# A change to a kernel

A Trainium2 kernel in raw Bass. Each change is traced through the code before it is run; then its result is given, and at the end why.

## The inputs

The reference program's inputs, by name, type and shape:

~~~text
L0_attn_x: float32 [16, 256, 128]
L0_attn_Wq: float32 [128, 128]
L0_attn_Wk: float32 [128, 128]
L0_attn_Wv: float32 [128, 128]
L0_attn_Wp: float32 [128, 128]
L0_attn_bp: float32 [128]
L0_attn_conv_w: float32 [128, 3]
L0_attn_conv_b: float32 [128]
L0_ffn_router_w: float32 [128, 8]
L0_ffn_router_b: float32 [8]
L0_ffn_gate_w: float32 [8, 128, 344]
L0_ffn_up_w: float32 [8, 128, 344]
L0_ffn_down_w: float32 [8, 344, 128]
L0_ffn_sh_gate_w: float32 [128, 344]
L0_ffn_sh_up_w: float32 [128, 344]
L0_ffn_sh_down_w: float32 [344, 128]
~~~

## The kernel

This version passes the check below. Parts that the changes do not touch are left out, as marked.

~~~python
from contextlib import ExitStack
import numpy as np
import concourse.bass as bass
from concourse import mybir
F32 = mybir.dt.float32
F32R = mybir.dt.float32r
I32 = mybir.dt.int32
ALU = mybir.AluOpType
ACT = mybir.ActivationFunctionType
AX = mybir.AxisListType
P = 128
BY_ACT = [0, 1, 4, 5]
NORM_VAR = 3
class Turn:
    def __init__(self, n, k, r, least):
        self.n, self.k, self.r, self.least = n, k, r, least
    def past(self, depth):
        if isinstance(self.n, int):
            return self.n >= depth
        assert self.least >= depth
        return True
def pipeline(eng, total, lag, ring, step, between=None, loop=True, peeled=1):
    def at(s, r, k, least):
        def turn(d):
            if isinstance(s, int):
                n = s - d
                return Turn(n, n % ring, n // ring, n) if 0 <= n < total else None
            return Turn(s - d, (k - d) % ring, r + (k - d) // ring, least - d)
        return turn
    for s in range(peeled * ring if loop else total):
        step(at(s, 0, s % ring, s))
        if between and s == 0:
            between()
    if loop:
        with eng.Fori(peeled, total // ring) as r:
            for k in range(ring):
                step(at(r * ring + k, r, k, peeled * ring + k))
    for s in range(total, total + lag):
        step(at(s, 0, s % ring, s))
class Chain:
    def __init__(self, eng, sem, start=0, hold=None):
        self.eng, self.sem, self.n, self.hold = eng, sem, start, hold
    def link(self, ins):
        self.n = self.n + 1
        ins.then_inc(self.sem, 1)
        self.eng.wait_ge(self.sem, self.n)
        if self.hold is not None:
            self.eng.sem_inc(self.hold, 1)
def build(nc, x, wqT, wkvT, wpT, bp, conv_w, conv_b, router_w, router_b,
          gate_w, up_w, down_w, sh_gate_w, sh_up_w, sh_down_w, out, slots, pair_out):
    B, S, D = x.shape
    NT = B * S // P
    G = 4
    NG = NT // G
    GT = G * P
    BG = GT // S
    TB = S // P
    HEADS = 16
    HD = D // HEADS
    E, _, F = gate_w.shape
    FC = [P, P, F - 2 * P]
    NC = len(FC)
    TILES = NT * 2 + E
    REC = D + 4
    LOW, ROW, HIGH = slice(0, 2 + D), slice(2, 2 + D), slice(2, REC)
    GU = 2 * F
    WCOLS = 2 * GU + NC * 2 * P
    TOK = NT * P
    EPS = 1e-5
    assert D == P and len(FC) == 3 and 0 < FC[2] <= P and TILES % 8 == 0
    with ExitStack() as ctx:
        def sb(name, shape, dt=F32):
            return ctx.enter_context(nc.sbuf_tensor(name, shape, dt))
        def sem(name):
            return ctx.enter_context(nc.semaphore(name))
        acc = sb("acc", [P, NT, D])
        rec = sb("rec", [P, NT, REC])
        xT = sb("xT", [P, NT * P])
        W = sb("W", [P, E + 1, WCOLS], F32R)
        stage = sb("stage", [P, 2, GU + NC * P])
        split = sb("split", [P, 8192], F32R)
        work = sb("work", [P, 8392])
        ident = sb("ident", [P, P])
        head_rows = sb("head_rows", [P, HEADS])
        head_block = sb("head_block", [P, HEADS, HD])
        before = sb("before", [P, P])
# ... lines 87 to 100 left out
        tile_ends = sb("tile_ends", [P, 2, TILES])
        tile_expert = sb("tile_expert", [P, TILES], I32)
        slot_lo = sb("slot_lo", [P, NT], I32)
        slot_hi = sb("slot_hi", [P, NT], I32)
        tile_no = sb("tile_no", [P, TILES])
        mv = sb("mv", [P, NT, 2])
        small = sb("small", [P, 14, NT])
        cols = sb("cols", [P, 6, E])
# ... lines 109 to 112 left out
        def area(base):
            at = [0]
            def take(*shape):
                n = int(np.prod(shape))
                v = base[:, at[0]:at[0] + n]
                at[0] += n
                if len(shape) == 2:
                    return v.rearrange("p (a b) -> p a b", a=shape[0])
                return v
            return take
        take = area(work)
# ... lines 124 to 134 left out
        take = area(work[:, routing_at:])
        L = take(NT, E)
        ex = take(NT, E)
        first = take(NT, E)
# ... lines 139 to 145 left out
        stats = work[:, routing_at:routing_at + NT * 6].rearrange("p (t s) -> p t s", s=6)
        take = area(work)
        silu_s = take(2, GT)
        h_s = take(2, GT)
        y_s = take(G, D)
        take = area(work)
        FP = NC * P
        silu_e = take(2, F)
        h_e = take(2, FP)
        y_half = take(2, D)
        y_buf = take(4, D)
        xs = stage[:, :, :].rearrange("p a b -> p (a b)")[:, 0:8 * REC].rearrange("p (t w) -> p t w", w=REC)
        take = area(split)
        xh_s = take(2, GT)
        xl_s = take(2, GT)
        hh_s = take(2 * NC, GT)
        hl_s = take(2 * NC, GT)
        take = area(split)
        xh_e = take(2, D)
        xl_e = take(2, D)
        hh_e = take(2, FP)
        hl_e = take(2, FP)
        def w_gu(e, part, which):
            a = part * GU + which * F
            return W[:, e, a:a + F]
        def w_down(e):
            return W[:, e, 2 * GU:WCOLS].rearrange("p (c w) -> p c w", c=NC)
        PS = ctx.enter_context(nc.psum_tensor("PS", [P, 8, 512], F32))
        kv_psum = PS[:, 1:3, :].rearrange("p b (t w) -> p (b t) w", w=2 * D)
        consts_in = sem("consts_in")
        x_in = [sem(f"x_in{j}") for j in range(NG)]
# ... lines 177 to 185 left out
        ln_step = sem("ln_step")
        std_ready = sem("std_ready")
        xn_ready = sem("xn_ready")
        bias_added = sem("bias_added")
        xT_mm = sem("xT_mm")
        xT_out = sem("xT_out")
        logits_mm = sem("logits_mm")
        rt_step = sem("rt_step")
        tile_step = sem("tile_step")
        shifted = sem("shifted")
        exp_ready = sem("exp_ready")
# ... lines 197 to 199 left out
        tiles_ready = sem("tiles_ready")
# ... lines 201 to 212 left out
        num_mm = sem("num_mm")
# ... lines 214 to 220 left out
        proj_mm = sem("proj_mm")
        proj_added = sem("proj_added")
# ... lines 223 to 232 left out
        sh_added = sem("sh_added")
# ... lines 234 to 236 left out
        ex_xh = sem("ex_xh")
# ... lines 238 to 242 left out
        ex_hh = sem("ex_hh")
# ... lines 244 to 261 left out
        N_CONST = 8
        @block.sync
        def _(sp):
            for g in range(NG):
                sp.dma_start(acc[:, G * g:G * g + G, :], x_rows[:, G * g:G * g + G, :]).then_inc(x_in[g], 16)
            def load_weights(gate, up, down, k):
                sp.dma_start(stage[:, k, 0:F], gate).then_inc(stage_in[k], 16)
                sp.dma_start(stage[:, k, F:GU], up).then_inc(stage_in[k], 16)
                d = stage[:, k, GU:].rearrange("p (c w) -> p c w", c=NC)
                sp.dma_start(d[:, 0:2, :], down[0:2 * P, :].rearrange("(c p) w -> p c w", p=P)).then_inc(stage_in[k], 16)
                sp.dma_start(d[0:FC[2], 2, :], down[2 * P:F, :]).then_inc(stage_in[k], 16)
            sp.wait_ge(stage_clear, 1)
            load_weights(sh_gate_w, sh_up_w, sh_down_w, 0)
            load_weights(gate_w[0], up_w[0], down_w[0], 1)
            sp.wait_ge(pad_ready, 1)
            sp.dma_start(slot_rows, pad[:, :].unsqueeze(1).to_broadcast([P, TILES, REC])).then_inc(slots_cleared, 16)
            for e in range(1, E):
                sp.wait_ge(w_split, e)
                load_weights(gate_w[e], up_w[e], down_w[e], (e + 1) % 2)
            sp.wait_ge(w_split, E + 1)
            sp.wait_ge(spread, 16 * 2 * NT)
            def xs_load(turn):
                t = turn(0)
                if t.past(2):
                    sp.wait_ge(ex_xT_mm, 4 * t.n - 4)
                    sp.sem_inc(sp_loads, 1)
                    sp.wait_ge(meta_ready, t.n - 1)
                    sp.sem_inc(sp_loads, 1)
                sp.dma_start(xs[:, 4 * t.k:4 * t.k + 4, :],
                             slot_rows[:, bass.ds(t.n * 4, 4), :]).then_inc(xs_in[t.k], 16)
            pipeline(sp, TILES // 4, 0, 2, xs_load)
            for j in range(4):
                sp.wait_ge(y_sent[j], 16 * TILES // 4)
            pair = pair_out.rearrange("(t p) d -> p t d", p=P)
            Q = NT // 4
            for j in range(4):
                sp.dma_start(xT[:, j * Q * P:(j + 1) * Q * P].rearrange("p (t d) -> p t d", d=D),
                             pair[:, j * Q:(j + 1) * Q, :]).then_inc(pair_in[j], 16)
                sp.dma_start(rec[:, j * Q:(j + 1) * Q, ROW],
                             pair[:, NT + j * Q:NT + (j + 1) * Q, :]).then_inc(pair_in[j], 16)
            for j in range(4):
                sp.wait_ge(fin_ready, j + 1)
                sp.dma_start(out_rows[:, j * Q:(j + 1) * Q, :], acc[:, j * Q:(j + 1) * Q, :]).then_inc(stored, 16)
            sp.wait_ge(stored, 64)
        @block.gpsimd
        def _(pool):
# ... lines 308 to 338 left out
            for n in range(E + 1):
                if n == 4:
                    pool.wait_ge(consts_in, 16 * N_CONST)
                    pool.wait_ge(xn_ready, NG)
                    pool.tensor_tensor(acc[:, :, :], acc[:, :, :], bpb[:, :].unsqueeze(1).to_broadcast([P, NT, D]),
                                       ALU.add).then_inc(bias_added, 1)
# ... lines 345 to 347 left out
                if n in BY_ACT:
                    pool.wait_ge(w_high_act, BY_ACT.index(n) + 1)
                else:
                    pool.tensor_copy(W[:, e, 0:GU], stage[:, k, 0:GU])
# ... lines 352 to 354 left out
                pool.tensor_tensor(W[:, e, GU:2 * GU], stage[:, k, 0:GU], W[:, e, 0:GU].bitcast(F32), ALU.subtract)
                pool.tensor_tensor(d[:, :, P:2 * P], d_in, d[:, :, 0:P].bitcast(F32), ALU.subtract).then_inc(w_split, 1)
            pool.wait_ge(routed, 1)
            pool.wait_ge(slots_cleared, 16)
            for t in range(NT):
                for at, part in ((slot_lo, LOW), (slot_hi, HIGH)):
                    pool.indirect_dma_start(out=slots.rearrange("n (a b) -> (n a) b", b=2), out_offset=bass.IndirectOffsetOnAxis(ap=at[:, t:t + 1], axis=0),
                                            in_=rec[:, t, part], in_offset=None).then_inc(spread, 16)
            def slot_data(t):
                pool.wait_ge(xs_in[t.k], 16 * (t.r + 1))
                if t.past(2):
                    for j in range(4):
                        pool.wait_ge(y_sent[j], 16 * (t.n - 1))
                        pool.sem_inc(sends, 1)
                c = Chain(pool, meta_step, t.n * 4, hold=sends)
                four = slice(4 * t.k, 4 * t.k + 4)
                m4 = xs[:, four, :]
                place, none = meta[:, 2 * t.k, :], meta[:, 2 * t.k + 1, :]
                pool.tensor_tensor(wslot[:, four], m4[:, :, 1], m4[:, :, REC - 1], ALU.add)
                c.link(pool.tensor_tensor(place, m4[:, :, 0], m4[:, :, REC - 2], ALU.add))
                c.link(pool.tensor_single_scalar(none, place, float(2 * TOK), ALU.is_ge))
                c.link(pool.tensor_tensor(none, none, slot_id[:, bass.ds(t.n * 4, 4)], ALU.mult))
                c.link(pool.tensor_tensor(place, place, none, ALU.add))
                pool.tensor_copy(dest[:, four], place).then_inc(meta_ready, 1)
# ... lines 379 to 395 left out
        def _(pe):
            pe.wait_ge(masks_ready, 1)
            pe.wait_ge(consts_in, 16 * N_CONST)
            def norm_step(turn):
                if t := turn(0):
                    pe.wait_ge(xn_ready, t.n + 1)
                    if t.past(2):
                        pe.wait_ge(xT_out, t.n - 1)
                    for j in range(G):
                        m = nc.tensor.transpose(PS[:, t.k, j * P:(j + 1) * P], rec[:, t.n * G + j, ROW], ident[:, :])
                    m.then_inc(xT_mm, 1)
                if t := turn(1):
                    pe.wait_ge(xT_out, t.n + 1)
                    for j in range(t.n * G, t.n * G + G):
                        m = nc.tensor.matmul(PS[:, 4, j * E:(j + 1) * E], xT[:, j * P:(j + 1) * P], router_sb[:, :],
                                             start=True, stop=True)
                    m.then_inc(logits_mm, 1)
            pipeline(pe, NG, 1, 2, norm_step, loop=False)
            def count_tokens():
                pe.wait_ge(chosen_ready, 1)
                m = chosen.rearrange("p t e -> p (t e)")
                nc.tensor.matmul(PS[:, 6, 0:NT * E], before[:, :], m, start=True, stop=True)
                nc.tensor.matmul(PS[:, 6, NT * E:2 * NT * E], ones[:, :], m, start=True, stop=True).then_inc(counts_mm, 1)
            def attention_step(turn):
                if t := turn(0):
                    pe.wait_ge(xr_in[t.k], 16 * (t.r + 1))
                    if t.past(1):
                        pe.wait_ge(q_ready, t.n)
                    nc.tensor.matmul(PS[:, 0, :], wq_sb[:, :], xr[:, t.k, :], start=True, stop=True).then_inc(q_mm, 1)
                    if t.past(1):
                        pe.wait_ge(k_ready, t.n)
                    for j in range(G):
                        m = nc.tensor.matmul(PS[:, 1 + j // 2, (j % 2) * 2 * D:(j % 2 + 1) * 2 * D],
                                             xr[:, t.k, j * P:(j + 1) * P], wkv_sb[:, :], start=True, stop=True)
                    m.then_inc(kv_mm, 1)
                if t := turn(1):
                    pe.wait_ge(k_ready, t.n + 1)
                    pe.wait_ge(v_act, t.n + 1)
                    if t.past(1):
                        pe.wait_ge(kvm_ready, t.n)
                    for j in range(G):
                        b, i = j // TB, j % TB
                        m = nc.tensor.matmul(PS[:, 3, b * (D + 1):(b + 1) * (D + 1)], kb[:, t.k * G + j, :],
                                             vb[:, t.k * G + j, :], start=(i == 0), stop=(i == TB - 1))
                    m.then_inc(state_mm, 1)
                if t := turn(2):
                    pe.wait_ge(attn_ready, t.n + 1)
                    if t.past(1):
                        pe.wait_ge(at_ready, t.n)
                    for j in range(G):
                        m = nc.tensor.transpose(PS[:, 6, j * P:(j + 1) * P], attn[:, j, :], ident[:, :])
                    m.then_inc(atT_mm, 1)
                if t := turn(1):
                    pe.wait_ge(kvm_ready, t.n + 1)
                    pe.wait_ge(q_ready, t.n + 1)
                    if t.past(1):
                        pe.wait_ge(attn_ready, t.n)
                    for j in range(G):
                        w = D + HEADS
                        m = nc.tensor.matmul(PS[:, 4 + j // 2, (j % 2) * w:(j % 2 + 1) * w],
                                             qT[:, t.k, j * P:(j + 1) * P], kvm[:, t.k * BG + j // TB, :],
                                             start=True, stop=True)
                    m.then_inc(num_mm, 1)
                if t := turn(2):
                    pe.wait_ge(at_ready, t.n + 1)
                    if t.past(1):
                        pe.wait_ge(proj_added, t.n)
                    for j in range(G):
                        m = nc.tensor.matmul(PS[:, 7, j * D:(j + 1) * D], atT[:, t.k, j * P:(j + 1) * P], wp_sb[:, :],
                                             start=True, stop=True)
                    m.then_inc(proj_mm, 1)
            pipeline(pe, NG, 2, 2, attention_step, between=count_tokens, peeled=2)
            pe.wait_ge(w_split, 1)
            def products(out_ap, left, right):
                (lh, ll), (rh, rl) = left, right
                nc.tensor.matmul(out_ap, lh, rh, start=True, stop=False)
                nc.tensor.matmul(out_ap, lh, rl, start=False, stop=False)
                return nc.tensor.matmul(out_ap, ll, rh, start=False, stop=True)
            def shared_step(turn):
                gu, y = turn(1), turn(2)
                for c in range(NC):
                    if gu:
                        par = (gu.k + c) % 2
                        if c == 0:
                            pe.wait_ge(sh_xl, gu.n + 1)
                        if gu.past(1) or c >= 2:
                            pe.wait_ge(sh_h, gu.n * NC + c - 1)
                        for which in range(2):
                            a = which * F + c * P
                            m = products(PS[0:FC[c], 2 * which + par, :],
                                         (W[:, E, a:a + FC[c]], W[:, E, GU + a:GU + a + FC[c]]),
                                         (xh_s[:, gu.k, :], xl_s[:, gu.k, :]))
                        m.then_inc(sh_gu_mm, 1)
                    if c == NC - 1 and y:
                        pe.wait_ge(sh_hl, y.n * NC + NC)
                        if y.past(2):
                            pe.wait_ge(sh_added, y.n - 1)
                        for j in range(G):
                            m = down(PS[:, 4 + 2 * y.k + j // 2, (j % 2) * 2 * P:(j % 2 + 1) * 2 * P], w_down(E),
                                     lambda c, h, j=j: (hh_s, hl_s)[h][0:FC[c], y.k * NC + c, j * P:(j + 1) * P])
                        m.then_inc(sh_y_mm, 1)
            def down(out_ap, wd, hidden):
                for c in range(NC):
                    nc.tensor.matmul(out_ap, hidden(c, 0), wd[0:FC[c], c, :], start=(c == 0), stop=False)
                    m = nc.tensor.matmul(out_ap[:, 0:D], hidden(c, 1), wd[0:FC[c], c, 0:P],
                                         start=False, stop=(c == NC - 1))
                return m
            pipeline(pe, NG, 2, 2, shared_step, peeled=2)
            pe.wait_ge(tiles_ready, 1)
            pe.wait_ge(w_split, E + 1)
            pe.wait_ge(h_clear, 1)
            def experts_of(first):
                return list(nc.values_load_multi_w_load_instructions(
                    tile_expert[0:1, bass.ds(first, 4)], engines=(mybir.EngineType.PE,), min_val=0, max_val=E - 1,
                    skip_runtime_bounds_check_because="a count of seven comparisons")[1])
            known = {}
            def expert_step(turn):
                if t := turn(1):
                    if t.k == 7:
                        known.update(enumerate(experts_of(t.n - 3), 4))
                    if t.k % 4 == 0:
                        known.update(enumerate(experts_of(t.n), t.k))
                if t := turn(0):
                    pe.wait_ge(xs_in[t.k // 4], 16 * (t.r + 1))
                    if t.past(1):
                        pe.wait_ge(ex_xl, t.n)
                    nc.tensor.transpose(PS[:, 6, 0:P], xs[:, t.k, ROW],
                                        ident[:, :]).then_inc(ex_xT_mm, 1)
                if t := turn(1):
                    w = W[:, bass.ds(known[t.k], 1), 0:2 * GU].rearrange("p e w -> p (e w)")
                    pe.wait_ge(ex_xl, t.n + 1)
                    if t.past(2):
                        pe.wait_ge(ex_h, t.n - 1)
                    p = t.k % 2
                    g, u = PS[:, p, 0:F], PS[:, 2 + p, 0:F]
                    nc.tensor.matmul(g, xh_e[:, p, :], w[:, 0:F], start=True, stop=False)
                    nc.tensor.matmul(g, xh_e[:, p, :], w[:, GU:GU + F], start=False, stop=False)
                    nc.tensor.matmul(u, xh_e[:, p, :], w[:, F:GU], start=True, stop=False)
                    nc.tensor.matmul(u, xh_e[:, p, :], w[:, GU + F:2 * GU], start=False, stop=False)
                    nc.tensor.matmul(g, xl_e[:, p, :], w[:, 0:F], start=False, stop=True)
                    nc.tensor.matmul(u, xl_e[:, p, :], w[:, F:GU], start=False, stop=True).then_inc(ex_gu_mm, 1)
                if t := turn(2):
                    pe.wait_ge(ex_h, t.n + 1)
                    if t.past(2):
                        pe.wait_ge(ex_hl, t.n - 1)
                    p = t.k % 2
                    for c in range(NC):
                        m = nc.tensor.transpose(PS[:, 4 + p, c * P:(c + 1) * P], h_e[:, p, c * P:(c + 1) * P], ident[:, :])
                    m.then_inc(ex_hT_mm, 1)
                if t := turn(3):
                    wd = W[:, bass.ds(known[t.k], 1), 2 * GU:WCOLS].rearrange("p e (c w) -> p (e c) w", c=NC)
                    pe.wait_ge(ex_hl, t.n + 1)
                    if t.past(1):
                        pe.wait_ge(ex_y, t.n)
                    p = t.k % 2
                    down(PS[:, 7, 0:2 * P], wd,
                         lambda c, h, p=p: (hh_e, hl_e)[h][0:FC[c], p, c * P:(c + 1) * P]).then_inc(ex_y_mm, 1)
            pipeline(pe, TILES, 3, 8, expert_step)
        @block.scalar
        def _(act):
# ... lines 556 to 559 left out
            act.dma_start(bpb[:, :], bp.partition_broadcast(P)).then_inc(consts_in, 16)
            def high_parts(turns):
                for n in turns:
                    act.wait_ge(stage_in[n % 2], 64 * (n // 2 + 1))
                    e = (n - 1) % (E + 1)
                    nc.scalar.copy(W[:, e, 0:GU], stage[:, n % 2, 0:GU])
                    nc.scalar.copy(w_down(e)[:, :, 0:P],
                                   stage[:, n % 2, GU:].rearrange("p (c w) -> p c w", c=NC)).then_inc(w_high_act, 1)
            high_parts(BY_ACT[:2])
            act.wait_ge(ln_step, NORM_VAR)
            nc.scalar.activation(small[:, 1, :], small[:, 0, :], ACT.Sqrt).then_inc(std_ready, 1)
            def norm_step(turn):
                if t := turn(0):
                    act.wait_ge(xT_mm, t.n + 1)
                    nc.scalar.copy(xT[:, bass.ds(t.n * GT, GT)], PS[:, t.k, :]).then_inc(xT_out, 1)
            pipeline(act, NG, 0, 2, norm_step)
            high_parts(BY_ACT[2:])
            act.wait_ge(shifted, 1)
            nc.scalar.activation(ex, ex, ACT.Exp).then_inc(exp_ready, 1)
            act.wait_ge(shifted, 2)
            nc.scalar.activation(small[:, 5, :], small[:, 5, :], ACT.Exp).then_inc(exp_ready, 1)
            def attention_step(turn):
                if t := turn(1):
                    act.wait_ge(q_mm, t.n + 1)
                    if t.past(2):
                        act.wait_ge(num_mm, t.n - 1)
                    nc.scalar.activation(qT[:, t.k, :], PS[:, 0, :], ACT.Relu, scale=-1.0).then_inc(act_step, 1)
                    act.wait_ge(act_step, 2 * t.n + 1)
                    nc.scalar.activation(qT[:, t.k, :], qT[:, t.k, :], ACT.Exp, scale=-1.0).then_inc(q_act, 1)
                    act.wait_ge(kv_mm, t.n + 1)
                    if t.past(2):
                        act.wait_ge(state_mm, t.n - 1)
                    kk = kb[:, t.k * G:(t.k + 1) * G, :]
                    nc.scalar.activation(kk, kv_psum[:, :, 0:D], ACT.Relu, scale=-1.0).then_inc(act_step, 1)
                    nc.scalar.copy(vb[:, t.k * G:(t.k + 1) * G, 0:D], kv_psum[:, :, D:2 * D]).then_inc(v_act, 1)
                    act.wait_ge(act_step, 2 * t.n + 2)
                    nc.scalar.activation(kk, kk, ACT.Exp, scale=-1.0).then_inc(k_act, 1)
                if t := turn(0):
                    act.dma_start(xr[:, t.k, :], xT[:, bass.ds(t.n * GT, GT)]).then_inc(xr_in[t.k], 16)
                if t := turn(1):
                    if t.past(2):
                        act.wait_ge(at_ready, t.n - 1)
                        act.sem_inc(act_holds, 1)
                    nc.scalar.activation(loc[:, t.k, :], xT[:, bass.ds(t.n * GT, GT)], ACT.Identity,
                                         bias=cb[:, 0:1], scale=cw[:, 1:2]).then_inc(loc_act, 1)
            act.wait_ge(xT_out, NG)
            pipeline(act, NG, 1, 2, attention_step, peeled=2)
            act.wait_ge(proj_mm, NG)
            y_psum = [PS[:, 4 + 2 * k:6 + 2 * k, :].rearrange("p b (t w) -> p (b t) w", w=2 * P) for k in range(2)]
            def shared_step(turn):
                if t := turn(3):
                    act.wait_ge(sh_y_mm, t.n + 1)
                    if t.past(1):
                        act.wait_ge(sh_added, t.n)
                    nc.scalar.copy(y_s, y_psum[t.k][:, :, P:2 * P]).then_inc(sh_y_act, 1)
                gu, before_gu = turn(1), turn(2)
                for c in range(NC):
                    if gu:
                        par, m = (gu.k + c) % 2, gu.n * NC + c
                        act.wait_ge(sh_gu_mm, m + 1)
                        if gu.past(1) or c >= 2:
                            act.wait_ge(sh_h, m - 1)
                        nc.scalar.activation(silu_s[0:FC[c], par, :], PS[0:FC[c], par, :], ACT.Silu).then_inc(sh_silu, 1)
                    t, c1 = (gu, c - 1) if c else (before_gu, NC - 1)
                    if t:
                        act.wait_ge(sh_h, t.n * NC + c1 + 1)
                        if t.past(2):
                            act.wait_ge(sh_y_mm, t.n - 1)
                        nc.scalar.copy(hh_s[0:FC[c1], t.k * NC + c1, :], h_s[0:FC[c1], (t.k + c1) % 2, :]).then_inc(sh_hh, 1)
                    if c == 0 and (t := turn(0)):
                        if t.past(2):
                            act.wait_ge(sh_gu_mm, NC * (t.n - 1))
                        nc.scalar.copy(xh_s[:, t.k, :], xT[:, bass.ds(t.n * GT, GT)]).then_inc(sh_xh, 1)
            pipeline(act, NG, 3, 2, shared_step, peeled=2)
            act.wait_ge(sh_added, NG)
            def expert_step(turn):
                if t := turn(0):
                    act.wait_ge(ex_xT_mm, t.n + 1)
                    if t.past(2):
                        act.wait_ge(ex_gu_mm, t.n - 1)
                    p = t.k % 2
                    nc.scalar.copy(xh_e[:, p, :], PS[:, 6, 0:P]).then_inc(ex_xh, 1)
                if t := turn(1):
                    p = t.k % 2
                    act.wait_ge(ex_gu_mm, t.n + 1)
                    if t.past(2):
                        act.wait_ge(ex_h, t.n - 1)
                    nc.scalar.activation(silu_e[:, p, :], PS[:, p, 0:F], ACT.Silu).then_inc(ex_silu, 1)
                if t := turn(2):
                    p = t.k % 2
                    act.wait_ge(ex_hT_mm, t.n + 1)
                    if t.past(2):
                        act.wait_ge(ex_y_mm, t.n - 1)
                    nc.scalar.copy(hh_e[:, p, :], PS[:, 4 + p, 0:FP]).then_inc(ex_hh, 1)
                if t := turn(3):
                    p = t.k % 2
                    act.wait_ge(ex_y_mm, t.n + 1)
                    act.wait_ge(meta_ready, 2 * t.r + t.k // 4 + 1)
                    if t.past(2):
                        act.wait_ge(ex_y, t.n - 1)
                    nc.scalar.activation(y_half[:, p, :], PS[:, 7, P:2 * P], ACT.Copy,
                                         scale=wslot[:, t.k:t.k + 1]).then_inc(ex_y_act, 1)
            pipeline(act, TILES, 3, 8, expert_step)
        @block.vector
        def _(dve):
            V = nc.vector
            for g in range(NG):
                dve.wait_ge(x_in[g], 16)
                for j in range(G):
                    m = V.bn_stats(stats[:, g * G + j, :], acc[:, g * G + j, :])
            c = Chain(dve, ln_step)
            c.link(m)
            for t in range(NT):
                m = V.bn_aggr(mv[:, t, :], stats[:, t, :])
            c.link(m)
            veps, std, r, t1, t2, rstd = (small[:, i, :] for i in range(6))
            c.link(V.tensor_scalar(veps, mv[:, :, 1], EPS, None, ALU.add))
            assert c.n == NORM_VAR
            dve.wait_ge(std_ready, 1)
            c.link(V.reciprocal(r, std))
            c.link(V.tensor_tensor(t1, r, r, ALU.mult))
            c.link(V.tensor_tensor(t2, t1, veps, ALU.mult))
            c.link(V.tensor_scalar(t1, t2, -0.5, 1.5, ALU.mult, ALU.add))
            c.link(V.tensor_tensor(rstd, r, t1, ALU.mult))
            for t in range(NT):
                m = V.tensor_scalar(rec[:, t, ROW], acc[:, t, :], mv[:, t, 0:1], rstd[:, t:t + 1],
                                    ALU.subtract, ALU.mult)
                if t % G == G - 1:
                    m.then_inc(xn_ready, 1)
            c = Chain(dve, rt_step)
            def by_token(v):
                return v.unsqueeze(2).to_broadcast([P, NT, E])
            def by_expert(v):
                return v.unsqueeze(1).to_broadcast([P, NT, E])
            (m1, i1, m2, i2, ssum, e2, p1, p2, t1, t2, w1, w2, hi, lo) = (small[:, i, :] for i in range(14))
            dve.wait_ge(masks_ready, 1)
            dve.wait_ge(consts_in, 16 * N_CONST)
            dve.wait_ge(logits_mm, NG)
            c.link(V.tensor_tensor(L, PS[:, 4, 0:NT * E].rearrange("p (t e) -> p t e", e=E), by_expert(rbias[:, :]), ALU.add))
            c.link(V.tensor_reduce(m1, L, AX.X, ALU.max))
            V.tensor_tensor(ex, L, by_token(m1), ALU.subtract).then_inc(shifted, 1)
            def largest(values, m, i, mask):
                c.link(V.tensor_tensor(tmp, values, by_token(m), ALU.is_equal))
                c.link(V.scalar_tensor_tensor(tmp, tmp, -float(E), by_expert(expert_id_up[:, :]), ALU.mult, ALU.add))
                c.link(V.tensor_reduce(i, tmp, AX.X, ALU.min))
                c.link(V.tensor_tensor(mask, by_expert(expert_id[:, :]), by_token(i), ALU.is_equal))
            largest(L, m1, i1, first)
            c.link(V.scalar_tensor_tensor(L2, first, -3.0e38, L, ALU.mult, ALU.add))
            c.link(V.tensor_reduce(m2, L2, AX.X, ALU.max))
            V.tensor_tensor(e2, m2, m1, ALU.subtract).then_inc(shifted, 1)
            largest(L2, m2, i2, second)
            V.tensor_tensor(chosen, first, second, ALU.add).then_inc(chosen_ready, 1)
# ... lines 712 to 754 left out
            def attention_step(turn):
# ... lines 756 to 788 left out
                if t := turn(1):
                    dve.wait_ge(num_mm, t.n + 1)
                    for b in range(2):
                        m = V.tensor_scalar(den[:, 2 * b:2 * b + 2, :], num_psum[b][:, :, D:D + HEADS], 1e-6, None, ALU.max)
                    m.then_inc(num_step, 1)
                    dve.wait_ge(num_step, 2 * t.n + 1)
                    V.reciprocal(rden, den).then_inc(num_step, 1)
                    dve.wait_ge(num_step, 2 * t.n + 2)
                    if t.past(1):
# ... lines 798 to 804 left out
                if t := turn(2):
                    dve.wait_ge(proj_mm, t.n + 1)
                    a = acc[:, bass.ds(t.n * G, G), :].rearrange("p t d -> p (t d)")
                    V.tensor_tensor(a, PS[:, 7, :], a, ALU.add).then_inc(proj_added, 1)
            pipeline(dve, NG, 2, 2, attention_step, peeled=2)
            c = Chain(dve, tile_step)
            at, nxt = tile_ends[:, 0, :], tile_ends[:, 1, :]
            c.link(V.tensor_scalar(at, tile_no[:, :], ends[:, 0:1], None, ALU.is_ge))
            for e in range(1, E - 1):
                c.link(V.scalar_tensor_tensor(nxt, tile_no[:, :], ends[:, e:e + 1], at, ALU.is_ge, ALU.add))
                at, nxt = nxt, at
            V.tensor_copy(tile_expert[:, :], at).then_inc(tiles_ready, 1)
            def shared_step(turn):
                if t := turn(3):
                    dve.wait_ge(sh_y_act, t.n + 1)
                    a = acc[:, bass.ds(t.n * G, G), :]
                    V.tensor_tensor(a, PS[:, 4 + 2 * t.k:6 + 2 * t.k, :].rearrange("p b (t w) -> p (b t) w", w=2 * P)[:, :, 0:P],
                                    a, ALU.add).then_inc(sh_step, 1)
                    dve.wait_ge(sh_step, t.n + 1)
                    V.tensor_tensor(a, a, y_s, ALU.add).then_inc(sh_added, 1)
                gu, before_gu = turn(1), turn(2)
                for c in range(NC):
                    if gu:
                        par, m, f = (gu.k + c) % 2, gu.n * NC + c, FC[c]
                        dve.wait_ge(sh_silu, m + 1)
                        if gu.past(1) or c >= 2:
                            dve.wait_ge(sh_hl, m - 1)
                        V.tensor_tensor(h_s[0:f, par, :], PS[0:f, 2 + par, :], silu_s[0:f, par, :], ALU.mult).then_inc(sh_h, 1)
                    t, c1 = (gu, c - 1) if c else (before_gu, NC - 1)
                    if t:
                        dve.wait_ge(sh_hh, t.n * NC + c1 + 1)
                        V.tensor_tensor(hl_s[0:FC[c1], t.k * NC + c1, :], h_s[0:FC[c1], (t.k + c1) % 2, :],
                                        hh_s[0:FC[c1], t.k * NC + c1, :].bitcast(F32), ALU.subtract).then_inc(sh_hl, 1)
                    if c == 0 and (t := turn(0)):
                        dve.wait_ge(sh_xh, t.n + 1)
                        V.tensor_tensor(xl_s[:, t.k, :], xT[:, bass.ds(t.n * GT, GT)], xh_s[:, t.k, :].bitcast(F32),
                                        ALU.subtract).then_inc(sh_xl, 1)
            pipeline(dve, NG, 3, 2, shared_step, peeled=2)
            dve.wait_ge(sh_added, NG)
            V.memset(h_e[:, :, F:FP], 0.0).then_inc(h_clear, 1)
            def expert_step(turn):
                if t := turn(0):
                    dve.wait_ge(ex_xh, t.n + 1)
                    p = t.k % 2
                    V.tensor_tensor(xl_e[:, p, :], PS[:, 6, 0:P], xh_e[:, p, :].bitcast(F32),
                                    ALU.subtract).then_inc(ex_xl, 1)
                if t := turn(1):
                    p = t.k % 2
                    dve.wait_ge(ex_silu, t.n + 1)
                    if t.past(2):
                        dve.wait_ge(ex_hT_mm, t.n - 1)
                    V.tensor_tensor(h_e[:, p, 0:F], PS[:, 2 + p, 0:F], silu_e[:, p, :], ALU.mult).then_inc(ex_h, 1)
                if t := turn(2):
                    p = t.k % 2
                    dve.wait_ge(ex_hh, t.n + 1)
                    V.tensor_tensor(hl_e[:, p, :], PS[:, 4 + p, 0:FP], hh_e[:, p, :].bitcast(F32),
                                    ALU.subtract).then_inc(ex_hl, 1)
                if t := turn(3):
                    p = t.k % 2
                    dve.wait_ge(ex_y_act, t.n + 1)
                    if t.past(4):
                        dve.wait_ge(y_sent[t.k % 4], 16 * (2 * t.r + t.k // 4))
                    V.scalar_tensor_tensor(y_buf[:, t.k % 4, :], PS[:, 7, 0:P],
                                           wslot[:, t.k:t.k + 1], y_half[:, p, :], ALU.mult, ALU.add).then_inc(ex_y, 1)
            pipeline(dve, TILES, 3, 8, expert_step)
            Q = NT // 4
            for j in range(4):
# ... lines 872 to 875 left out
                dve.wait_ge(fin_step, j + 1)
                V.tensor_tensor(a, a, rec[:, j * Q:(j + 1) * Q, ROW], ALU.add).then_inc(fin_ready, 1)
_SHAPES = [("L0_attn_bp", None), ("L0_attn_conv_w", None), ("L0_attn_conv_b", None), ("L0_ffn_router_w", None),
           ("L0_ffn_router_b", None), ("L0_ffn_gate_w", None), ("L0_ffn_up_w", None), ("L0_ffn_down_w", None),
           ("L0_ffn_sh_gate_w", None), ("L0_ffn_sh_up_w", None), ("L0_ffn_sh_down_w", None)]
def kernel(**inputs):
# ... lines 882 to 885 left out
    def dram(name, a):
        a = np.ascontiguousarray(a)
        arrays[name] = a
        return nc.dram_tensor(name, a.shape, mybir.dt.from_np(a.dtype), kind="ExternalInput").ap()
# ... lines 890 to 894 left out
    out = nc.dram_tensor("out", x.shape, F32, kind="ExternalOutput").ap()
    tokens, d = x.shape[0] * x.shape[1], x.shape[2]
    n_slots = (2 * tokens // P + inputs["L0_ffn_gate_w"].shape[0]) * P
    slots = nc.dram_tensor("slots", (n_slots, d + 4), F32, kind="Internal").ap()
    pair_out = nc.dram_tensor("pair_out", (2 * tokens + n_slots, d), F32, kind="Internal").ap()
# ... lines 900 to 903 left out
~~~

## The check

Each version is built for the chip and then run in the instruction-level simulator with its race detector on. The run must end, and the outputs must be finite and agree with the reference within bounds. A version can fail by a data race, a semaphore race, a deadlock, NaN or inf, wrong values, a read of memory that it has not written, or a refusal by the build. The simulator fills memory that was never written with NaN and refuses most reads of bytes that still belong to an earlier tile. The race detector takes semaphore waits and drains, with what follows from them, as order. Queue order serves between TensorE's matmuls and transposes, except in the row-tile case below; on another engine it does not order a compute instruction's write after an earlier compute instruction's read, whatever the distance. It also counts as data races, when nothing orders them, two engines on one PSUM bank and 32-partition quadrant, reads included; two matmuls from different row tiles of one tiling mode into one bank and quadrant; and two Pool instructions in which different Q7 cores both read or both write the same 16 partitions, the cores being counted from each operand's start partition. A wait on an engine's compute instruction covers its earlier compute instructions. Most reads of SBUF or PSUM bytes last written under another tensor's name are refused, padding included.

## Change 1, to the kernel above

~~~diff
--- before.py
+++ after.py
@@ -10,7 +10,7 @@
 AX = mybir.AxisListType
 P = 128
 BY_ACT = [0, 1, 4, 5]
-NORM_VAR = 3
+NORM_VAR = [3, 11]
 class Turn:
     def __init__(self, n, k, r, least):
         self.n, self.k, self.r, self.least = n, k, r, least
@@ -19,7 +19,7 @@
             return self.n >= depth
         assert self.least >= depth
         return True
-def pipeline(eng, total, lag, ring, step, between=None, loop=True, peeled=1):
+def pipeline(eng, total, lag, ring, step, after={}, loop=True, peeled=1, first=0):
     def at(s, r, k, least):
         def turn(d):
             if isinstance(s, int):
@@ -27,16 +27,19 @@
                 return Turn(n, n % ring, n // ring, n) if 0 <= n < total else None
             return Turn(s - d, (k - d) % ring, r + (k - d) // ring, least - d)
         return turn
-    for s in range(peeled * ring if loop else total):
-        step(at(s, 0, s % ring, s))
-        if between and s == 0:
-            between()
+    def alone(steps):
+        for s in steps:
+            step(at(s, 0, s % ring, s))
+            if s in after:
+                after[s]()
+    alone(range(first, peeled * ring if loop else total))
     if loop:
         with eng.Fori(peeled, total // ring) as r:
             for k in range(ring):
                 step(at(r * ring + k, r, k, peeled * ring + k))
-    for s in range(total, total + lag):
-        step(at(s, 0, s % ring, s))
+    alone(range(total, total + lag))
+def first_turn(d):
+    return Turn(0, 0, 0, 0) if d == 0 else None
 class Chain:
     def __init__(self, eng, sem, start=0, hold=None):
         self.eng, self.sem, self.n, self.hold = eng, sem, start, hold
@@ -79,7 +82,8 @@
         W = sb("W", [P, E + 1, WCOLS], F32R)
         stage = sb("stage", [P, 2, GU + NC * P])
         split = sb("split", [P, 8192], F32R)
-        work = sb("work", [P, 8392])
+        split_x = sb("split_x", [P, 4, D], F32R)
+        work = sb("work", [P, 7368])
         ident = sb("ident", [P, P])
         head_rows = sb("head_rows", [P, HEADS])
         head_block = sb("head_block", [P, HEADS, HD])
@@ -148,7 +152,6 @@
         silu_s = take(2, GT)
         h_s = take(2, GT)
         y_s = take(G, D)
-        take = area(work)
         FP = NC * P
         silu_e = take(2, F)
         h_e = take(2, FP)
@@ -160,9 +163,8 @@
         xl_s = take(2, GT)
         hh_s = take(2 * NC, GT)
         hl_s = take(2 * NC, GT)
+        xh_e, xl_e = split_x[:, 0:2, :], split_x[:, 2:4, :]
         take = area(split)
-        xh_e = take(2, D)
-        xl_e = take(2, D)
         hh_e = take(2, FP)
         hl_e = take(2, FP)
         def w_gu(e, part, which):
@@ -360,6 +362,13 @@
                 for at, part in ((slot_lo, LOW), (slot_hi, HIGH)):
                     pool.indirect_dma_start(out=slots.rearrange("n (a b) -> (n a) b", b=2), out_offset=bass.IndirectOffsetOnAxis(ap=at[:, t:t + 1], axis=0),
                                             in_=rec[:, t, part], in_offset=None).then_inc(spread, 16)
+            c = Chain(pool, tile_step)
+            ended, count = tile_ends[:, 0, :], tile_ends[:, 1, :]
+            c.link(pool.memset(count, 0.0))
+            for e in range(E - 1):
+                c.link(pool.tensor_scalar(ended, tile_no[:, :], cols[:, 1, e:e + 1], None, ALU.is_ge))
+                c.link(pool.tensor_tensor(count, count, ended, ALU.add))
+            pool.tensor_copy(tile_expert[:, :], count).then_inc(tiles_ready, 1)
             def slot_data(t):
                 pool.wait_ge(xs_in[t.k], 16 * (t.r + 1))
                 if t.past(2):
@@ -464,7 +473,7 @@
                         m = nc.tensor.matmul(PS[:, 7, j * D:(j + 1) * D], atT[:, t.k, j * P:(j + 1) * P], wp_sb[:, :],
                                              start=True, stop=True)
                     m.then_inc(proj_mm, 1)
-            pipeline(pe, NG, 2, 2, attention_step, between=count_tokens, peeled=2)
+            pipeline(pe, NG, 2, 2, attention_step, after={0: count_tokens}, peeled=2)
             pe.wait_ge(w_split, 1)
             def products(out_ap, left, right):
                 (lh, ll), (rh, rl) = left, right
@@ -519,7 +528,7 @@
                     pe.wait_ge(xs_in[t.k // 4], 16 * (t.r + 1))
                     if t.past(1):
                         pe.wait_ge(ex_xl, t.n)
-                    nc.tensor.transpose(PS[:, 6, 0:P], xs[:, t.k, ROW],
+                    nc.tensor.transpose(PS[:, 4, 0:P], xs[:, t.k, ROW],
                                         ident[:, :]).then_inc(ex_xT_mm, 1)
                 if t := turn(1):
                     w = W[:, bass.ds(known[t.k], 1), 0:2 * GU].rearrange("p e w -> p (e w)")
@@ -540,7 +549,7 @@
                         pe.wait_ge(ex_hl, t.n - 1)
                     p = t.k % 2
                     for c in range(NC):
-                        m = nc.tensor.transpose(PS[:, 4 + p, c * P:(c + 1) * P], h_e[:, p, c * P:(c + 1) * P], ident[:, :])
+                        m = nc.tensor.transpose(PS[:, 6 + p, c * P:(c + 1) * P], h_e[:, p, c * P:(c + 1) * P], ident[:, :])
                     m.then_inc(ex_hT_mm, 1)
                 if t := turn(3):
                     wd = W[:, bass.ds(known[t.k], 1), 2 * GU:WCOLS].rearrange("p e (c w) -> p (e c) w", c=NC)
@@ -548,7 +557,7 @@
                     if t.past(1):
                         pe.wait_ge(ex_y, t.n)
                     p = t.k % 2
-                    down(PS[:, 7, 0:2 * P], wd,
+                    down(PS[:, 5, 0:2 * P], wd,
                          lambda c, h, p=p: (hh_e, hl_e)[h][0:FC[c], p, c * P:(c + 1) * P]).then_inc(ex_y_mm, 1)
             pipeline(pe, TILES, 3, 8, expert_step)
         @block.scalar
@@ -565,19 +574,23 @@
                     nc.scalar.copy(W[:, e, 0:GU], stage[:, n % 2, 0:GU])
                     nc.scalar.copy(w_down(e)[:, :, 0:P],
                                    stage[:, n % 2, GU:].rearrange("p (c w) -> p c w", c=NC)).then_inc(w_high_act, 1)
-            high_parts(BY_ACT[:2])
-            act.wait_ge(ln_step, NORM_VAR)
-            nc.scalar.activation(small[:, 1, :], small[:, 0, :], ACT.Sqrt).then_inc(std_ready, 1)
+            def root(h):
+                half = slice(h * NT // 2, (h + 1) * NT // 2)
+                act.wait_ge(ln_step, NORM_VAR[h])
+                nc.scalar.activation(small[:, 1, half], small[:, 0, half], ACT.Sqrt).then_inc(std_ready, 1)
             def norm_step(turn):
-                if t := turn(0):
-                    act.wait_ge(xT_mm, t.n + 1)
-                    nc.scalar.copy(xT[:, bass.ds(t.n * GT, GT)], PS[:, t.k, :]).then_inc(xT_out, 1)
-            pipeline(act, NG, 0, 2, norm_step)
-            high_parts(BY_ACT[2:])
-            act.wait_ge(shifted, 1)
-            nc.scalar.activation(ex, ex, ACT.Exp).then_inc(exp_ready, 1)
-            act.wait_ge(shifted, 2)
-            nc.scalar.activation(small[:, 5, :], small[:, 5, :], ACT.Exp).then_inc(exp_ready, 1)
+                t = turn(0)
+                act.wait_ge(xT_mm, t.n + 1)
+                nc.scalar.copy(xT[:, t.n * GT:(t.n + 1) * GT], PS[:, t.k, :]).then_inc(xT_out, 1)
+            root(0)
+            pipeline(act, NG, 0, 2, norm_step, loop=False,
+                     after={0: lambda: high_parts(BY_ACT[:1]), 1: lambda: high_parts(BY_ACT[1:2]), 2: lambda: root(1)})
+            def exponentials():
+                act.wait_ge(shifted, 1)
+                nc.scalar.activation(ex, ex, ACT.Exp).then_inc(exp_ready, 1)
+                act.wait_ge(shifted, 2)
+                nc.scalar.activation(small[:, 5, :], small[:, 5, :], ACT.Exp).then_inc(exp_ready, 1)
+                high_parts(BY_ACT[2:])
             def attention_step(turn):
                 if t := turn(1):
                     act.wait_ge(q_mm, t.n + 1)
@@ -603,8 +616,8 @@
                     nc.scalar.activation(loc[:, t.k, :], xT[:, bass.ds(t.n * GT, GT)], ACT.Identity,
                                          bias=cb[:, 0:1], scale=cw[:, 1:2]).then_inc(loc_act, 1)
             act.wait_ge(xT_out, NG)
-            pipeline(act, NG, 1, 2, attention_step, peeled=2)
-            act.wait_ge(proj_mm, NG)
+            pipeline(act, NG, 1, 2, attention_step, peeled=2, after={0: exponentials})
+            act.wait_ge(num_mm, NG)
             y_psum = [PS[:, 4 + 2 * k:6 + 2 * k, :].rearrange("p b (t w) -> p (b t) w", w=2 * P) for k in range(2)]
             def shared_step(turn):
                 if t := turn(3):
@@ -631,14 +644,13 @@
                             act.wait_ge(sh_gu_mm, NC * (t.n - 1))
                         nc.scalar.copy(xh_s[:, t.k, :], xT[:, bass.ds(t.n * GT, GT)]).then_inc(sh_xh, 1)
             pipeline(act, NG, 3, 2, shared_step, peeled=2)
-            act.wait_ge(sh_added, NG)
             def expert_step(turn):
                 if t := turn(0):
                     act.wait_ge(ex_xT_mm, t.n + 1)
                     if t.past(2):
                         act.wait_ge(ex_gu_mm, t.n - 1)
                     p = t.k % 2
-                    nc.scalar.copy(xh_e[:, p, :], PS[:, 6, 0:P]).then_inc(ex_xh, 1)
+                    nc.scalar.copy(xh_e[:, p, :], PS[:, 4, 0:P]).then_inc(ex_xh, 1)
                 if t := turn(1):
                     p = t.k % 2
                     act.wait_ge(ex_gu_mm, t.n + 1)
@@ -650,42 +662,44 @@
                     act.wait_ge(ex_hT_mm, t.n + 1)
                     if t.past(2):
                         act.wait_ge(ex_y_mm, t.n - 1)
-                    nc.scalar.copy(hh_e[:, p, :], PS[:, 4 + p, 0:FP]).then_inc(ex_hh, 1)
+                    nc.scalar.copy(hh_e[:, p, :], PS[:, 6 + p, 0:FP]).then_inc(ex_hh, 1)
                 if t := turn(3):
                     p = t.k % 2
                     act.wait_ge(ex_y_mm, t.n + 1)
                     act.wait_ge(meta_ready, 2 * t.r + t.k // 4 + 1)
                     if t.past(2):
                         act.wait_ge(ex_y, t.n - 1)
-                    nc.scalar.activation(y_half[:, p, :], PS[:, 7, P:2 * P], ACT.Copy,
+                    nc.scalar.activation(y_half[:, p, :], PS[:, 5, P:2 * P], ACT.Copy,
                                          scale=wslot[:, t.k:t.k + 1]).then_inc(ex_y_act, 1)
             pipeline(act, TILES, 3, 8, expert_step)
         @block.vector
         def _(dve):
             V = nc.vector
-            for g in range(NG):
-                dve.wait_ge(x_in[g], 16)
-                for j in range(G):
-                    m = V.bn_stats(stats[:, g * G + j, :], acc[:, g * G + j, :])
             c = Chain(dve, ln_step)
-            c.link(m)
-            for t in range(NT):
-                m = V.bn_aggr(mv[:, t, :], stats[:, t, :])
-            c.link(m)
-            veps, std, r, t1, t2, rstd = (small[:, i, :] for i in range(6))
-            c.link(V.tensor_scalar(veps, mv[:, :, 1], EPS, None, ALU.add))
-            assert c.n == NORM_VAR
-            dve.wait_ge(std_ready, 1)
-            c.link(V.reciprocal(r, std))
-            c.link(V.tensor_tensor(t1, r, r, ALU.mult))
-            c.link(V.tensor_tensor(t2, t1, veps, ALU.mult))
-            c.link(V.tensor_scalar(t1, t2, -0.5, 1.5, ALU.mult, ALU.add))
-            c.link(V.tensor_tensor(rstd, r, t1, ALU.mult))
-            for t in range(NT):
-                m = V.tensor_scalar(rec[:, t, ROW], acc[:, t, :], mv[:, t, 0:1], rstd[:, t:t + 1],
-                                    ALU.subtract, ALU.mult)
-                if t % G == G - 1:
-                    m.then_inc(xn_ready, 1)
+            for h in range(2):
+                half = slice(h * NT // 2, (h + 1) * NT // 2)
+                for t in range(NT)[half]:
+                    if t % G == 0:
+                        dve.wait_ge(x_in[t // G], 16)
+                    m = V.bn_stats(stats[:, t, :], acc[:, t, :])
+                c.link(m)
+                for t in range(NT)[half]:
+                    m = V.bn_aggr(mv[:, t, :], stats[:, t, :])
+                c.link(m)
+                veps, std, r, t1, t2, rstd = (small[:, i, half] for i in range(6))
+                c.link(V.tensor_scalar(veps, mv[:, half, 1], EPS, None, ALU.add))
+                assert c.n == NORM_VAR[h]
+                dve.wait_ge(std_ready, h + 1)
+                c.link(V.reciprocal(r, std))
+                c.link(V.tensor_tensor(t1, r, r, ALU.mult))
+                c.link(V.tensor_tensor(t2, t1, veps, ALU.mult))
+                c.link(V.tensor_scalar(t1, t2, -0.5, 1.5, ALU.mult, ALU.add))
+                c.link(V.tensor_tensor(rstd, r, t1, ALU.mult))
+                for t in range(NT)[half]:
+                    m = V.tensor_scalar(rec[:, t, ROW], acc[:, t, :], mv[:, t, 0:1], small[:, 5, t:t + 1],
+                                        ALU.subtract, ALU.mult)
+                    if t % G == G - 1:
+                        m.then_inc(xn_ready, 1)
             c = Chain(dve, rt_step)
             def by_token(v):
                 return v.unsqueeze(2).to_broadcast([P, NT, E])
@@ -805,15 +819,7 @@
                 if t := turn(2):
                     dve.wait_ge(proj_mm, t.n + 1)
                     a = acc[:, bass.ds(t.n * G, G), :].rearrange("p t d -> p (t d)")
-                    V.tensor_tensor(a, PS[:, 7, :], a, ALU.add).then_inc(proj_added, 1)
-            pipeline(dve, NG, 2, 2, attention_step, peeled=2)
-            c = Chain(dve, tile_step)
-            at, nxt = tile_ends[:, 0, :], tile_ends[:, 1, :]
-            c.link(V.tensor_scalar(at, tile_no[:, :], ends[:, 0:1], None, ALU.is_ge))
-            for e in range(1, E - 1):
-                c.link(V.scalar_tensor_tensor(nxt, tile_no[:, :], ends[:, e:e + 1], at, ALU.is_ge, ALU.add))
-                at, nxt = nxt, at
-            V.tensor_copy(tile_expert[:, :], at).then_inc(tiles_ready, 1)
+                    V.tensor_tensor(a, PS[:, 5, :], a, ALU.add).then_inc(proj_added, 1)
             def shared_step(turn):
                 if t := turn(3):
                     dve.wait_ge(sh_y_act, t.n + 1)
@@ -839,14 +845,14 @@
                         dve.wait_ge(sh_xh, t.n + 1)
                         V.tensor_tensor(xl_s[:, t.k, :], xT[:, bass.ds(t.n * GT, GT)], xh_s[:, t.k, :].bitcast(F32),
                                         ALU.subtract).then_inc(sh_xl, 1)
-            pipeline(dve, NG, 3, 2, shared_step, peeled=2)
-            dve.wait_ge(sh_added, NG)
+            pipeline(dve, NG, 2, 2, attention_step, peeled=2, after={NG: lambda: shared_step(first_turn)})
+            pipeline(dve, NG, 3, 2, shared_step, peeled=2, first=1)
             V.memset(h_e[:, :, F:FP], 0.0).then_inc(h_clear, 1)
             def expert_step(turn):
                 if t := turn(0):
                     dve.wait_ge(ex_xh, t.n + 1)
                     p = t.k % 2
-                    V.tensor_tensor(xl_e[:, p, :], PS[:, 6, 0:P], xh_e[:, p, :].bitcast(F32),
+                    V.tensor_tensor(xl_e[:, p, :], PS[:, 4, 0:P], xh_e[:, p, :].bitcast(F32),
                                     ALU.subtract).then_inc(ex_xl, 1)
                 if t := turn(1):
                     p = t.k % 2
@@ -857,14 +863,14 @@
                 if t := turn(2):
                     p = t.k % 2
                     dve.wait_ge(ex_hh, t.n + 1)
-                    V.tensor_tensor(hl_e[:, p, :], PS[:, 4 + p, 0:FP], hh_e[:, p, :].bitcast(F32),
+                    V.tensor_tensor(hl_e[:, p, :], PS[:, 6 + p, 0:FP], hh_e[:, p, :].bitcast(F32),
                                     ALU.subtract).then_inc(ex_hl, 1)
                 if t := turn(3):
                     p = t.k % 2
                     dve.wait_ge(ex_y_act, t.n + 1)
                     if t.past(4):
                         dve.wait_ge(y_sent[t.k % 4], 16 * (2 * t.r + t.k // 4))
-                    V.scalar_tensor_tensor(y_buf[:, t.k % 4, :], PS[:, 7, 0:P],
+                    V.scalar_tensor_tensor(y_buf[:, t.k % 4, :], PS[:, 5, 0:P],
                                            wslot[:, t.k:t.k + 1], y_half[:, p, :], ALU.mult, ALU.add).then_inc(ex_y, 1)
             pipeline(dve, TILES, 3, 8, expert_step)
             Q = NT // 4
~~~

### Trace

1. The diff in order.
   - `NORM_VAR` becomes a list. `pipeline` gains `after` and `first`, and `first_turn` is added.
   - `work` shrinks by 1024 columns, and `split_x` adds 4*128 = 512. The expert areas of `work` move behind the shared ones. `xh_e` and `xl_e` move to `split_x`.
   - Pool computes `tile_expert` from `cols[:, 1, e]` through `tile_step`.
   - PE: `count_tokens` goes through `after`. In the experts the x transpose moves from bank 6 to 4, hT from 4+p to 6+p, and the down product from 7 to 5.
   - ACT: `root(h)`, an unrolled `norm_step`, `exponentials` after attention step 0, `num_mm` in place of `proj_mm`, no `sh_added` wait before the experts, and the new expert banks.
   - DVE: layer norm in halves. The projection add reads `PS[:, 5, :]`. The tile chain is removed. Shared turn 0 runs inside the attention drain. Expert banks follow.

2. Layer norm counts. One half links stats, aggr, veps, reciprocal, two mults, the tensor_scalar and the rstd mult, which is 8. Half 0 reaches 3 after veps and half 1 reaches 8+3 = 11, so both match `NORM_VAR`. `std_ready` is 1, then 2. Each half has its own columns of `small`, and each dependent DVE instruction follows a link.

3. Can ACT block before `root(1)`? The call comes after s = 2, so `xT_mm` must reach 3 and `xn_ready` 3. Half 0 supplies NG/2 groups. Attention with ring 2 and `peeled=2` has a loop only if NG > 4. `PS[:, 6, NT * E:2 * NT * E]` with E = 8 ("seven comparisons") bounds NT to 32, so NG to 8. With NG = 8, half 0 gives four groups, and three are needed. PE then stops at group 4 until half 1 arrives, and ACT has already issued the root. That closes for NG = 8.

4. `exponentials` after attention step 0. ACT step 0 only issues the `xr` DMA for n = 0 and the `loc` work is turn 1, so nothing there depends on DVE. `shifted` 1 and 2 come from DVE after `logits_mm` NG, which needs all `xT_out`, already given. `high_parts([4, 5])` waits for `stage_in`, fed by SP after `w_split`. Pool turns 2 and 3 need no ACT work, and turn 4 needs the third `w_high_act`. No cycle shows.

5. Pool tile chain. `count` is cleared, then `ended` and `count` are each linked before reuse. All operands are SBUF, so GpSimd may touch them. `tile_ends` loses its DVE writers, so `tile_step` has one incrementer. Pool's wait for `routed` precedes it. The writer of `cols[:, 1, :]` and the definition of `ends` are in left-out lines.

6. Work area. Shared takes 1024+1024+512 = 2560. Experts add 2F + 768 + 256 + 512, at most 2304, so 4864 of 7368. `silu_e`, `h_e` and `y_buf` no longer lie over shared buffers, so the early memset touches no live shared bytes. The routing and attention areas of `work` are left out.

7. Expert banks after shared. Bank 4 holds shared y for even turns. PE's transpose into bank 4 follows `pe.wait_ge(h_clear, 1)`. That memset is a DVE instruction after the last shared add, and the wait covers earlier DVE instructions. Each of those adds had waited for `sh_y_act`, so ACT's reads are covered too. ACT's first expert instruction waits for `ex_xT_mm`, downstream of that. Inside the experts, PE, ACT and DVE agree: 4 for x, 6+p for hT, 5 for down. The old waits carry over, being per turn.

8. DVE drain. At s = NG the attention step finishes turn 1 for n = NG-1, then `shared_step(first_turn)` waits `sh_xh` 1. ACT gives it after `num_mm` NG, which PE issues in its own step NG, before DVE's last turn. `gu` and `before_gu` are None, so only `xl_s` for n = 0 is made, and the later pipeline starts at `first=1`. The count stays right. Whether `xh_s` shares columns of `split` with `atT` rests on left-out lines.

9. The projection. PE's line is `nc.tensor.matmul(PS[:, 7, j * D:(j + 1) * D], atT...)` and appears in the diff as unchanged context. DVE now has `V.tensor_tensor(a, PS[:, 5, :], a, ALU.add).then_inc(proj_added, 1)`. Does anything put the projection into bank 5? In attention, bank 5 is written only by `PS[:, 4 + j // 2, (j % 2) * w:(j % 2 + 1) * w]` for j = 2, 3, with w = 128+16 = 144, so columns 0 to 287. The projection in bank 7 has no reader at all.

10. First trip. At DVE s = 2, n = 0, the wait is `proj_mm` ≥ 1. PE by then has issued num for n = 0 and n = 1 into columns 0..287 of bank 5, and the projection of n = 0 into bank 7. DVE reads all 512 columns of bank 5. Are columns 288..511 written before? The norm phase uses banks 0, 1 and 4. `count_tokens` uses 6, q uses 0, kv uses 1 and 2, state uses 3, and the attn transpose uses 6. Shared y reaches bank 5 only after attention. So 224 columns per partition were never written when the add reads them, and they hold the simulator's NaN fill. PSUM's bank clear touches bits, not data, per the Trainium skill's PSUM page, so no matmul's start fills them.

11. A race on the same line? PE's num for n = 2 waits `kvm_ready` 3, `q_ready` 3 and `attn_ready` 2. Whether one of those increments follows DVE's read depends on left-out lines of attention_step. For n = 0 itself, the `proj_mm` wait covers the earlier num matmuls, so that read is ordered after its writes. The middle trip would add num data and stale columns to `acc`; the last trip does likewise.

12. Weighing. The read of unwritten columns 288..511 of bank 5 is certain on every schedule and met at the first projection add. Were it let through, NaN would enter `acc`, and the low columns would be wrong as well. The bank race is only possible and comes later. The forecast is a failure by reading never-written PSUM, with NaN as the nearest other report.

Verdict before the run: it reads memory that it has not written, or goes out of bounds (chance of passing: 2 in 100).

### Result

The version read memory that it had not written, or went out of bounds.

~~~text
RuntimeError: Attempt to read data for psum tensor PS (id: 1) accessed memory that's partially uninitialized
~~~

## Trying a fix

Step 9 found the mismatch and step 10 the read that the message reports: tensor `PS`, partially uninitialized, is bank 5, whose columns 288 to 511 nothing has written when `proj_added` is first due. The DVE operand must return to bank 7, since num still occupies bank 5.

~~~diff
--- before.py
+++ after.py
@@ -820,5 +820,5 @@
                     dve.wait_ge(proj_mm, t.n + 1)
                     a = acc[:, bass.ds(t.n * G, G), :].rearrange("p t d -> p (t d)")
-                    V.tensor_tensor(a, PS[:, 5, :], a, ALU.add).then_inc(proj_added, 1)
+                    V.tensor_tensor(a, PS[:, 7, :], a, ALU.add).then_inc(proj_added, 1)
             def shared_step(turn):
                 if t := turn(3):
~~~

The four projection matmuls fill all 512 columns of bank 7 before `proj_mm`, and `proj_added` guards their reuse, so the add reads written, ordered data. The expert banks stay as the change set them. No semaphore count or space total moves. The remaining risk is a hidden second fault: early `xh_s` and `xl_s` writes over attention buffers in `split`, or the Pool chain's use of `cols[:, 1, e]`, both resting on left-out lines. A pass is likely. Chance of passing: 86 in 100.

The patched version passed the check.

The pass confirms that the bank 5 operand was the fault and that bank 7 cures it; the patched version was not run on a chip. No order is added, and only the one bank number of the change is taken back. The doubts over `split` and `cols[:, 1, e]`, which rest on left-out lines, raised no failure in this run, but no run tested those hunks alone. No other mismatched pair shows in the printed lines.

## Why change 1 failed

The rule is the check's: most reads of PSUM bytes that nothing has written, or that were last written under another tensor's name, are refused. Before the change the add read bank 7, which the four projection matmuls fill completely, and `dve.wait_ge(proj_mm, t.n + 1)` ordered it after them.

On a chip (not run), the Trainium skill's PSUM page says that PSUM data persists across kernels within a process and reads 0.0 in the first kernel of a fresh one. Stale or zero columns would be added to `acc`, and the projection would be lost. The output would be wrong there too.

The trace in hindsight. The forecast was right. Steps 9 and 10 decided it, and their widths recount correctly. Step 1's counts hold: 8392 - 7368 is 1024, and `split_x` has 4*128 = 512 columns. Step 7 says "the wait covers earlier DVE instructions", which the check's wording supports. Steps 5, 6, 8 and 11 rested partly on left-out lines. The patched version settles for the simulator the doubts of steps 5, 6 and 8, whose lines it keeps. Step 11's race, tied to the bank 5 read, goes with that read.

To carry over. When a change renumbers PSUM banks across several phases, pair each moved reader with the matmul that writes its bank in the same phase, and compare the columns written with the columns read.
